# Idle-time identity transposes on the tensor engine before attention and before the expert phase

A Trainium2 kernel in raw Bass, reviewed for correctness before it was run.

## The reference

~~~python
import numpy as np
import jax
import jax.numpy as jnp
def _softmax(x, axis=-1):
    return jax.nn.softmax(x, axis=axis)
def _gelu(x):
    return jax.nn.gelu(x, approximate=True)
def _silu(x):
    return jax.nn.silu(x)
def _sigmoid(x):
    return jax.nn.sigmoid(x)
def _layernorm(x, axis=-1, eps=1e-05):
    m = jnp.mean(x, axis=axis, keepdims=True)
    v = jnp.var(x, axis=axis, keepdims=True)
    return (x - m) / jnp.sqrt(v + eps)
def _scatter_add(tgt, idx, src, axis=0):
    return tgt.at[idx].add(src)
def _segment_sum(src, seg, n):
    return jax.ops.segment_sum(src, seg, n)
kernel_name = 'mk_lm_tower_d1_tok_ids1024_r4_413bc0'
def setup_inputs(seed: int=0):
    np.random.seed(seed)
    _w = jnp.asarray
    def _rec_inputs():
        import jax
        import jax.numpy as jnp
        _rk = jax.random.key(seed)
        x = jax.random.randint(jax.random.fold_in(_rk, 1), (8, 512), 0, 500, jnp.int32)
        return x
    x = _rec_inputs()
    def _L0_tok_setup():
        import jax, jax.numpy as jnp
        import numpy as np
        DIM = 256
        MAX_SEQ_LEN = 500
        KERNEL = 31
        B, N = (32, 500)
        key = jax.random.key(seed)
        k1, k2, k3, k4 = jax.random.split(key, 4)
        x = jax.random.randint(k1, (B, N), 0, MAX_SEQ_LEN)
        embed_table = jax.random.normal(k2, (MAX_SEQ_LEN, DIM), dtype=jnp.float32)
        bound = 1.0 / np.sqrt(KERNEL)
        conv_w = jax.random.uniform(k3, (DIM, 1, KERNEL), minval=-bound, maxval=bound, dtype=jnp.float32)
        conv_b = jax.random.uniform(k4, (DIM,), minval=-bound, maxval=bound, dtype=jnp.float32)
        return {'x': x, 'embed_table': embed_table, 'conv_w': conv_w, 'conv_b': conv_b}
    _L0_tok_all = _L0_tok_setup()
    _L0_tok_in = {k: v for k, v in _L0_tok_all.items() if k in ('embed_table', 'conv_w', 'conv_b')}
    del _L0_tok_all
    def _L0_attn_setup():
        import jax, jax.numpy as jnp
        import numpy as np
        HEADS = 16
        DIM_HEAD = 64
        SCALE = DIM_HEAD ** (-0.5)
        key = jax.random.key(seed)
        k1, k2, k3 = jax.random.split(key, 3)
        B, N, D = (4, 2048, 256)
        inner = HEADS * DIM_HEAD
        x = jax.random.normal(k1, (B, N, D), dtype=jnp.float32)
        w_qkv = jax.random.normal(k2, (D, 3 * inner), dtype=jnp.float32) * D ** (-0.5)
        w_out = jax.random.normal(k3, (inner, D), dtype=jnp.float32) * inner ** (-0.5)
        b_out = jnp.zeros((D,), dtype=jnp.float32)
        return {'x': x, 'w_qkv': w_qkv, 'w_out': w_out, 'b_out': b_out}
    _L0_attn_all = _L0_attn_setup()
    _L0_attn_in = {k: v for k, v in _L0_attn_all.items() if k in ('w_qkv', 'w_out', 'b_out')}
    del _L0_attn_all
    def _L0_ffn_setup():
        import jax, jax.numpy as jnp
        import numpy as np
        N_EMBD = 256
        EXPERT_SIZES = [(4, 256), (4, 512)]
        TOP_K = 2
        B, S = (1, 512)
        WIDTHS = []
        for count, size in EXPERT_SIZES:
            WIDTHS += [size] * count
        OFFSETS = np.concatenate([[0], np.cumsum(WIDTHS)]).astype(np.int64)
        E = len(WIDTHS)
        TOTAL_W = int(OFFSETS[-1])
        MAX_W = max(WIDTHS)
        def _stack_experts(w1, w2):
            W1e, W2e = ([], [])
            for e in range(E):
                off, wd = (int(OFFSETS[e]), WIDTHS[e])
                pad = MAX_W - wd
                W1e.append(jnp.pad(w1[:, off:off + wd], ((0, 0), (0, pad))))
                W2e.append(jnp.pad(w2[off:off + wd, :], ((0, pad), (0, 0))))
            return (jnp.stack(W1e), jnp.stack(W2e))
        key = jax.random.key(seed)
        k1, k2, k3, k4 = jax.random.split(key, 4)
        x = jax.random.normal(k1, (B, S, N_EMBD), jnp.float32)
        router_w = jax.random.normal(k2, (E, N_EMBD), jnp.float32) * 0.02
        w1 = jax.random.truncated_normal(k3, -3.0, 3.0, (N_EMBD, TOTAL_W), jnp.float32) * 0.02
        w2 = jax.random.truncated_normal(k4, -3.0, 3.0, (TOTAL_W, N_EMBD), jnp.float32) * 0.02
        return {'x': x, 'router_w': router_w, 'w1': w1, 'w2': w2}
    _L0_ffn_all = _L0_ffn_setup()
    _L0_ffn_in = {k: v for k, v in _L0_ffn_all.items() if k in ('router_w', 'w1', 'w2')}
    del _L0_ffn_all
    return {'x': x, 'L0_tok_embed_table': _L0_tok_in['embed_table'], 'L0_tok_conv_w': _L0_tok_in['conv_w'], 'L0_tok_conv_b': _L0_tok_in['conv_b'], 'L0_attn_w_qkv': _L0_attn_in['w_qkv'], 'L0_attn_w_out': _L0_attn_in['w_out'], 'L0_attn_b_out': _L0_attn_in['b_out'], 'L0_ffn_router_w': _L0_ffn_in['router_w'], 'L0_ffn_w1': _L0_ffn_in['w1'], 'L0_ffn_w2': _L0_ffn_in['w2']}
def reference(x, L0_tok_embed_table, L0_tok_conv_w, L0_tok_conv_b, L0_attn_w_qkv, L0_attn_w_out, L0_attn_b_out, L0_ffn_router_w, L0_ffn_w1, L0_ffn_w2):
    import jax
    import jax.numpy as jnp
    def _L0_tok_ref(x, embed_table, conv_w, conv_b):
        import jax, jax.numpy as jnp
        import numpy as np
        DIM = 256
        MAX_SEQ_LEN = 500
        KERNEL = 31
        B, N = (32, 500)
        y = embed_table[x]
        y = jnp.transpose(y, (0, 2, 1))
        y = jax.lax.conv_general_dilated(y, conv_w, window_strides=(1,), padding='SAME', dimension_numbers=('NCH', 'OIH', 'NCH'), feature_group_count=DIM)
        y = y + conv_b[None, :, None]
        return jnp.transpose(y, (0, 2, 1))
    def _L0_attn_ref(x, w_qkv, w_out, b_out):
        import jax, jax.numpy as jnp
        import numpy as np
        HEADS = 16
        DIM_HEAD = 64
        SCALE = DIM_HEAD ** (-0.5)
        B, N, D = x.shape
        h, d = (HEADS, DIM_HEAD)
        qkv = x @ w_qkv
        q, k, v = jnp.split(qkv, 3, axis=-1)
        def to_heads(t):
            return t.reshape(B, N, h, d).transpose(0, 2, 1, 3).reshape(B * h, N, d)
        q, k, v = map(to_heads, (q, k, v))
        q = jax.nn.softmax(q * SCALE, axis=-1)
        k = jax.nn.softmax(k, axis=-2)
        context = jnp.einsum('bnd,bne->bde', q, k)
        out = jnp.einsum('bde,bnd->bne', context, v)
        out = out.reshape(B, h, N, d).transpose(0, 2, 1, 3).reshape(B, N, h * d)
        return out @ w_out + b_out
    def _L0_ffn_ref(x, router_w, w1, w2):
        import jax, jax.numpy as jnp
        import numpy as np
        N_EMBD = 256
        EXPERT_SIZES = [(4, 256), (4, 512)]
        TOP_K = 2
        B, S = (1, 512)
        WIDTHS = []
        for count, size in EXPERT_SIZES:
            WIDTHS += [size] * count
        OFFSETS = np.concatenate([[0], np.cumsum(WIDTHS)]).astype(np.int64)
        E = len(WIDTHS)
        TOTAL_W = int(OFFSETS[-1])
        MAX_W = max(WIDTHS)
        def _stack_experts(w1, w2):
            W1e, W2e = ([], [])
            for e in range(E):
                off, wd = (int(OFFSETS[e]), WIDTHS[e])
                pad = MAX_W - wd
                W1e.append(jnp.pad(w1[:, off:off + wd], ((0, 0), (0, pad))))
                W2e.append(jnp.pad(w2[off:off + wd, :], ((0, pad), (0, 0))))
            return (jnp.stack(W1e), jnp.stack(W2e))
        b, s, d = x.shape
        xf = x.reshape(-1, d)
        logits = xf @ router_w.T
        probs = jax.nn.sigmoid(logits.astype(jnp.float32))
        topw, sel = jax.lax.top_k(probs, TOP_K)
        topw = topw / (topw.sum(-1, keepdims=True) + 1e-20)
        topw = topw.astype(x.dtype)
        onehot = sel[:, :, None] == jnp.arange(E)[None, None, :]
        combine = jnp.sum(topw[:, :, None] * onehot, axis=1)
        W1e, W2e = _stack_experts(w1, w2)
        h = jnp.einsum('td,edw->tew', xf, W1e)
        h = jnp.square(jax.nn.relu(h))
        y = jnp.einsum('tew,ewd->ted', h, W2e)
        out = jnp.einsum('ted,te->td', y, combine)
        return out.reshape(b, s, d)
    h = _L0_tok_ref(x, L0_tok_embed_table, L0_tok_conv_w, L0_tok_conv_b)
    h = h + _L0_attn_ref(_layernorm(h, axis=-1), L0_attn_w_qkv, L0_attn_w_out, L0_attn_b_out)
    h = h + _L0_ffn_ref(_layernorm(h, axis=-1), L0_ffn_router_w, L0_ffn_w1, L0_ffn_w2)
    return h
_drawn_inputs = setup_inputs
def setup_inputs(seed=0):
    import zlib
    import numpy as np
    out = dict(_drawn_inputs(seed))
    spreads = {'L0_attn_b_out': (0.0, 0.1)}
    factors = {}
    for name, (base, spread) in spreads.items():
        noise = np.random.default_rng([zlib.crc32(name.encode()), seed]).standard_normal(out[name].shape)
        drawn = base * np.exp(spread * noise) if base else spread * noise
        out[name] = jnp.asarray(drawn.astype(out[name].dtype))
    for name, factor in factors.items():
        out[name] = (out[name] * factor).astype(out[name].dtype)
    return out
~~~

## The kernel before

This version passed the check below.

Parts that the change does not touch are left out, as marked.

~~~python
from contextlib import ExitStack
from dataclasses import dataclass
from typing import Callable
import concourse.bass as bass
from concourse import mybir
F32 = mybir.dt.float32
F32R = mybir.dt.float32r
BF16 = mybir.dt.bfloat16
I32 = mybir.dt.int32
U32 = mybir.dt.uint32
ALU = mybir.AluOpType
ACT = mybir.ActivationFunctionType
AX = mybir.AxisListType.X
P = 128
BATCHES, SEQ, DIM = 8, 512, 256
TOKENS = BATCHES * SEQ
TAPS = 31
PAD = TAPS // 2
HEADS, DH = 16, 64
INNER = HEADS * DH
SCALE = DH ** -0.5
EPS = 1e-5
BLK = 32
CG = P // BLK
NBLK = SEQ // BLK
GROUPS = DIM // CG
SETS = GROUPS // 4
WIN = 2 * BLK
PITCH = 64
KC = DIM // P
TT = SEQ // P
PAIRS = INNER // P
COLS = P // TT
VOCAB = 500
VC = -(-VOCAB // P)
PICKED = 10
GATHERED = BLK - PICKED
EXPERTS = 8
NARROW_W, MAXW = 256, 512
WIDTHS = [NARROW_W] * 4 + [MAXW] * 4
NARROW = sum(w == NARROW_W for w in WIDTHS)
WIDE = EXPERTS - NARROW
FC = MAXW // P
TOPK = 2
QROWS = TOKENS + P
FILLER_ROW = EXPERTS * QROWS
ROW = DIM + 2
TILES = TOKENS * TOPK // P + EXPERTS - 1
AHEAD = 2
SLOTS = 8
TABLE = -(-TILES // SLOTS) * SLOTS
FILLERS = TABLE - TOKENS * TOPK // P
TURN = 2
RING = 4
TOTAL_W = sum(WIDTHS)
@dataclass
class Programs:
    sync: Callable
    gpsimd: Callable
    scalar: Callable
    vector: Callable
    tensor: Callable
    queued: object = None
    stored: object = None
class Batch:
    def __init__(self, n, par, half):
        self.n, self.par, self.half = n, par, half
    def nth(self, per, k):
        return self.n * per + k
    def is_first(self, count):
        return self.n < count
class Dispatch:
    def __init__(self, sbuf, sem):
        self.filler = sbuf("filler", [P, ROW])
        self.filler_at = sbuf("filler_at", [P, FILLERS, 2], I32)
        self.count = sbuf("count", [P, EXPERTS])
        self.count_i = sbuf("count_i", [P, EXPERTS], I32)
        self.tiles = sbuf("tiles", [P, EXPERTS])
        self.upto = sbuf("upto", [P, EXPERTS, EXPERTS])
        self.end = sbuf("end", [P, EXPERTS])
        self.end_i = sbuf("end_i", [P, EXPERTS], I32)
        self.tile_no = sbuf("tile_no", [1, TABLE])
        self.row_of = sbuf("row_of", [1, TABLE], I32)
        self.word_of = sbuf("word_of", [1, TABLE // SLOTS], I32)
        self.apart = sbuf("apart", [1, TABLE], I32)
        self.consts, self.filler_ready, self.ends_ready, self.filled, self.chain, self.ready = (sem(n) for n in (
            "table_consts", "filler_ready", "ends_ready", "filled", "table_chain", "table_ready"))
def wait_apart(engine, sem, value, passed):
    engine.wait_ge(sem, value)
    engine.sem_inc(passed, 1)
def unless_none(fn):
    def part(b, *args):
        if b is not None:
            fn(b, *args)
    return part
def head_at(a, r):
    return 4 * (a // 2) + 2 * r + a % 2
def on_all(vector):
    return vector.partition_broadcast(P)
def tower(nc, x, embeddings, conv_w, conv_b, w_qkv, w_out, b_out, router_w, w1, w2, out):
    top = ExitStack()
    with top:
        bank = [top.enter_context(nc.psum_tensor(f"bank{i}", [P, 512], F32)) for i in range(8)]
        def sem(name):
            return top.enter_context(nc.semaphore(name))
        def sbuf(stack, name, shape, dt=F32):
            return stack.enter_context(nc.sbuf_tensor(name, shape, dt))
        taps_d = nc.dram_tensor("taps_d", [DIM + 1, PITCH], F32).ap()
        h_d = nc.dram_tensor("h_d", [TOKENS, DIM], F32).ap()
        queue_d = nc.dram_tensor("queue_d", [FILLER_ROW + FILLERS * P, ROW], F32).ap()
        ident = sbuf(top, "ident", [P, P])
        base = sbuf(top, "base", [P, EXPERTS])
        base0 = sbuf(top, "base0", [P, EXPERTS])
        store = sbuf(top, "store", [P, 3, TOTAL_W])
        table = Dispatch(lambda *args: sbuf(top, *args), sem)
        w1_first = sbuf(top, "w1_first", [P, 2, EXPERTS * MAXW], F32R)
        wqk_hi, wqk_lo = (w1_first[:, n].rearrange("p (k n) -> p k n", k=KC) for n in range(2))
        with ExitStack() as early:
            second_half = sbuf(early, "second_half", [P, 2 * EXPERTS * MAXW])[:]
        w1_second = sbuf(top, "w1_second", [P, 2, EXPERTS * MAXW], F32R)
        w1_parts = (w1_first, w1_second)
        w1_hi_ready, w1_lo_ready, w1_zero = (sem(n) for n in ("w1_hi_ready", "w1_lo_ready", "w1_zero"))
        h_stored = sem("h_stored")
        loaded = [sem(f"loaded{i}") for i in range(2)]
        raw_in = [sem(f"raw_in{n}") for n in range(4)]
        with ExitStack() as attn_ctx:
            wv_t = sbuf(attn_ctx, "wv_t", [P, PAIRS, DIM])
            wo = sbuf(attn_ctx, "wo", [P, PAIRS, DIM])
            bo_all = sbuf(attn_ctx, "bo_all", [P, DIM])
            h_in = sbuf(attn_ctx, "h_in", [P, 2, TT, DIM])
            rw_t = sbuf(attn_ctx, "rw_t", [P, KC, COLS])
            with ExitStack() as conv_ctx:
                convolve(nc, conv_ctx, sem, bank, ident, x, embeddings, conv_w, conv_b, w_qkv, w_out, b_out,
                         taps_d, store, h_in, loaded, router_w, rw_t, second_half, wqk_hi, wqk_lo, wv_t, wo, bo_all)
            with ExitStack() as ctx:
                attending = attend(nc, ctx, sem, bank, ident, base, base0, rw_t, w1, w2, h_d, store, h_in, loaded, h_stored, raw_in,
                       table, queue_d, out, second_half, wqk_hi, wqk_lo, wv_t, wo, bo_all,
                       w1_parts, w1_hi_ready, w1_lo_ready, w1_zero)
        with ExitStack() as ctx:
            expert_work = experts(nc, ctx, sem, bank, ident, store, raw_in, table, queue_d, out, w1_parts, w1_lo_ready,
                                  w1_zero, attending.queued, attending.stored)
            with nc.Block() as block:
                @block.sync
                def _(sp):
                    attending.sync(sp)
                    expert_work.sync(sp)
                @block.gpsimd
                def _(pool):
                    attending.gpsimd(pool)
                    expert_work.gpsimd(pool)
                @block.scalar
                def _(act):
                    attending.scalar(act)
                    expert_work.scalar(act)
                @block.vector
                def _(dve):
                    attending.vector(dve)
                    expert_work.vector(dve)
                @block.tensor
                def _(pe):
                    attending.tensor(pe)
                    expert_work.tensor(pe)
def convolve(nc, ctx, sem, bank, ident, x, embeddings, conv_w, conv_b, w_qkv, w_out, b_out,
             taps_d, store, h_in, loaded, router_w, rw_t, second_half, wqk_hi, wqk_lo, wv_t, wo, bo_all):
    def sbuf(name, shape, dt=F32):
        return ctx.enter_context(nc.sbuf_tensor(name, shape, dt))
    ids = sbuf("ids", [P, BLK], I32)
    rows = second_half.rearrange("p (i c) -> p i c", c=DIM)
    turned = sbuf("turned", [P, 4, 4, NBLK + 1, BATCHES])
    taps = sbuf("taps", [P, KC, TAPS])
    padded = sbuf("padded", [P, KC, PITCH])
# ... lines 172 to 200 left out
    def load_windows(eng, q):
        width = 16 * PITCH
        src = bass.AP(taps_d.tensor, 16 * q * PITCH, [[1, BLK], [GROUPS * PITCH, CG], [1, width]])
        eng.dma_start(windows[:, 16 * q:16 * q + 16, :].rearrange("p g w -> p (g w)"), src
                      ).then_inc(windows_in[q], 16)
# ... lines 206 to 211 left out
    with nc.Block() as block:
# ... lines 213 to 241 left out
        def _(pool):
            nc.gpsimd.memset(ident[:], 0.0).then_inc(ident_zero, 1)
            pool.wait_ge(ident_zero, 1)
            nc.gpsimd.affine_select(out=ident[:], in_=ident[:], compare_op=ALU.not_equal, fill=1.0, base=0,
                                    pattern=[[-1, P]], channel_multiplier=1).then_inc(ident_ready, 1)
            nc.gpsimd.iota(word_no[:], [[P, VC]], base=0, channel_multiplier=1,
# ... lines 248 to 287 left out
        def _(dve):
# ... lines 289 to 294 left out
            dve.wait_ge(ident_ready, 1)
            nc.vector.tensor_reduce(same_ch[:], ident[:].rearrange("p (i c) -> p c i", c=CG), AX, ALU.add
                                    ).then_inc(masks_ready, 1)
            nc.vector.tensor_reduce(tail_rows[:], ident[:, P - CG * PAD:P], AX, ALU.add).then_inc(masks_ready, 1)
            nc.vector.tensor_reduce(head_rows[:], ident[:, 0:P - CG * PAD], AX, ALU.add).then_inc(masks_ready, 1)
            dve.wait_ge(masks_ready, 3)
            def take_hot(n):
# ... lines 302 to 348 left out
            for s in range(SETS):
                if s + 2 < SETS:
                    take_turned(s + 2)
                add_bias(s)
        @block.tensor
        def _(pe):
            def turn(s):
# ... lines 356 to 359 left out
                for g in range(4):
                    last = nc.tensor.transpose(bank[s % 4][:, P * g:P * g + P],
                                               rows.rearrange("p i (c g) -> p g (i c)", c=CG)[:, 4 * s + g],
                                               ident[:])
                last.then_inc(rows_turned, 1)
            def conv(s):
# ... lines 366 to 371 left out
                for g in range(4):
                    o = bank[4 + s % 4][:, P * g:P * g + P]
                    cols = turned[:, s % 4, g].rearrange("p s b -> p (s b)")
                    m = banded[:, (s // 4) % 2, 4 * (s % 4) + g]
                    nc.tensor.matmul(o, cols[:, 0:P], m[:, :, BLK:WIN], start=True, stop=False)
                    last = nc.tensor.matmul(o, cols[:, BATCHES:BATCHES + P], m[:, :, 0:BLK],
                                            start=False, stop=True)
                last.then_inc(conv_done, 1)
            def spread(n):
                if n >= 2:
                    pe.wait_ge(hot_ready, n - 1)
                i = GATHERED + n
                nc.tensor.matmul(bank[5 + n % 2][:, 0:P], ids_f[:, i:i + 1].to_broadcast([P, P]), ident[:],
                                 start=True, stop=True).then_inc(ids_spread, 1)
            def pick(n):
# ... lines 387 to 389 left out
                for k in range(VC):
                    last = nc.tensor.matmul(bank[7 if n % 2 else 4][:, 0:DIM], hot[:, n % 2, k], words[:, k],
                                            start=(k == 0), stop=(k == VC - 1))
                last.then_inc(picked_psum, 1)
# ... lines 394 to 403 left out
            for n in range(4):
                for a in range(2):
                    for k in range(KC):
                        last = nc.tensor.transpose(bank[n][:, 256 * a + P * k:256 * a + P * k + P],
                                                   wv[:, k, P * (2 * n + a):P * (2 * n + a) + P], ident[:])
                last.then_inc(wv_turned, 1)
            pe.wait_ge(rw_in, 16)
            pe.wait_ge(picked, PICKED)
            for k in range(KC):
                last = nc.tensor.transpose(bank[4][:, EXPERTS * k:EXPERTS * k + EXPERTS], rw[:, P * k:P * k + P],
                                           ident[0:EXPERTS, 0:EXPERTS])
            last.then_inc(rw_turned, 1)
            pe.wait_ge(gathered, 16 * GATHERED)
# ... lines 417 to 429 left out
def stored_h(store, b):
    return store[b::BATCHES].rearrange("p a n -> p (a n)")[:, 0:BLK * DIM]
def store_h(sp, h_d, store, b):
    return sp.dma_start(h_d.rearrange("(b s o) c -> s b (o c)", b=BATCHES, o=BLK)[:, b], stored_h(store, b))
def piece(store, n, dst):
    r = store[:, n % 3]
# ... lines 436 to 446 left out
def attend(nc, ctx, sem, bank, ident, base, base0, rw_t, w1, w2, h_d, store, h_in, loaded, h_stored, raw_in,
           table, queue_d, out, second_half, wqk_hi, wqk_lo, wv_t, wo, bo_all,
           w1_parts, w1_hi_ready, w1_lo_ready, w1_zero):
    def sbuf(name, shape, dt=F32):
        return ctx.enter_context(nc.sbuf_tensor(name, shape, dt))
# ... lines 452 to 478 left out
    logits_t = x2_t[:, 0, 0:P]
    row = sbuf("row", [P, TT, TOPK, ROW])
    prob = sbuf("prob", [P, TT, EXPERTS])
    best = sbuf("best", [P, TT, 8])
    best_at = sbuf("best_at", [P, TT, 8], U32)
    best_atf = sbuf("best_atf", [P, TOPK, TT])
    top_sum = sbuf("top_sum", [P, TT])
    which = sbuf("which", [P, TOPK * TT, EXPERTS])
    counted = sbuf("counted", [P, TT * EXPERTS], BF16)
    place = sbuf("place", [P, TT, EXPERTS])
    placed = sbuf("placed", [P, TOPK * TT, EXPERTS])
    slotf = sbuf("slotf", [P, TOPK * TT])
    slot = sbuf("slot", [P, TOPK * TT], U32)
    before = sbuf("before", [P, P], BF16)
    every = sbuf("every", [P, P], BF16)
# ... lines 494 to 507 left out
    stats2_ready, var2_ready, rstd2_ready, row_ready, x2t_ready = (
        sem(n) for n in ("stats2_ready", "var2_ready", "rstd2_ready", "row_ready", "x2t_ready"))
    prob_exp_ready, counted_ready, rank_psum, slots_ready, queued = (
        sem(n) for n in ("prob_exp_ready", "counted_ready", "rank_psum", "slots_ready", "queued"))
    route_chain, logits_psum, logits_ready, dve_passed, pool_passed, pe_passed = (
        sem(n) for n in ("route_chain", "logits_psum", "logits_ready", "dve_passed", "pool_passed", "pe_passed"))
    QK_USES, Q_UNITS, TAIL_USES = 2 + 2 * TT + PAIRS, 2 * TT, 12
    LN_LINKS, Q_LINKS, TAIL_LINKS, BEST_LINKS, ROUTE_LINKS = 1, 2 * Q_UNITS, 2, 6, 15
# ... lines 516 to 521 left out
    def steps(engine, step):
        batches = [Batch(n, n % 2, n // 2) for n in range(BATCHES)]
        def at(n):
            return batches[n] if 0 <= n < BATCHES else None
        for n in range(-1, BATCHES + 2):
            step(at(n), at(n - 1), at(n + 1), at(n - 2))
    def sync(sp):
        @unless_none
        def load(b):
            if b.is_first(2):
                if b.n == 1:
                    for later in range(2, BATCHES):
                        store_h(sp, h_d, store, later).then_inc(h_stored, 16)
                return
            sp.wait_ge(xn_ready, b.nth(1, -1))
            sp.wait_ge(res_ready, b.nth(1, -1))
            if b.is_first(3):
                sp.wait_ge(h_stored, 16 * (BATCHES - 2))
                for par in range(2):
                    sp.wait_ge(loaded[par], 16)
# ... lines 542 to 568 left out
    def gpsimd(pool):
# ... lines 570 to 627 left out
        def enqueue(b):
            wait_apart(pool, slots_ready, b.nth(1, 1), pool_passed)
            for c in range(TOPK):
                for t in range(TT):
                    pool.indirect_dma_start(
                        out=queue_d, in_=row[:, t, c, :], in_offset=None,
                        out_offset=bass.IndirectOffsetOnAxis(ap=slot[:, TT * c + t:TT * c + t + 1], axis=0)
                    ).then_inc(queued, 16)
        @unless_none
        def w1_pads(last):
            pool.wait_ge(qk_psum, BATCHES * QK_USES)
            pool.wait_ge(tail_psum, last.nth(TAIL_USES, 2))
            for kk in range(KC):
# ... lines 641 to 660 left out
    def scalar(act):
# ... lines 662 to 704 left out
        def w1_high(last, kk):
            act.wait_ge(raw_in[kk], 16)
            act.wait_ge(qk_psum, BATCHES * QK_USES)
            act.wait_ge(tail_psum, last.nth(TAIL_USES, 2))
            for src, dst in piece(store, kk, w1_parts[kk][:, 0]):
# ... lines 710 to 751 left out
    def vector(dve):
# ... lines 753 to 838 left out
        def ln2_apply(b):
            dve.wait_ge(rstd2_ready, b.nth(1, 1))
            if not (b.is_first(1)):
                dve.wait_ge(queued, b.nth(16 * TOPK * TT, 0))
            for t in range(TT):
                last = nc.vector.tensor_scalar(row[:, t, :, 0:DIM],
                                               res[:, b.par, t].unsqueeze(1).to_broadcast([P, TOPK, DIM]),
                                               mean_var2[:, t, 0:1], rstd2[:, t:t + 1], ALU.subtract, ALU.mult)
            last.then_inc(row_ready, 1)
        @unless_none
        def route_best(b):
# ... lines 850 to 861 left out
            then(last)
            then(nc.vector.tensor_copy(best_atf[:], best_at[:, :, 0:TOPK].rearrange("p t c -> p c t")))
            full = [P, TOPK * TT, EXPERTS]
            then(nc.vector.tensor_tensor(
                which[:], expert_no[:].unsqueeze(1).to_broadcast(full),
# ... lines 867 to 871 left out
        def route_slots(b):
# ... lines 873 to 883 left out
            then(nc.vector.reciprocal(top_sum[:], top_sum[:]))
            nc.vector.tensor_tensor(row[:, :, :, DIM], best[:, :, 0:TOPK],
                                    top_sum[:].unsqueeze(2).to_broadcast([P, TT, TOPK]), ALU.mult)
            then(nc.vector.tensor_copy(row[:].bitcast(I32)[:, :, :, DIM + 1],
                                       token_no[:].unsqueeze(2).to_broadcast([P, TT, TOPK])))
            then(nc.vector.tensor_scalar(token_no[:], token_no[:], float(SEQ), None, ALU.add))
            for c in range(TOPK):
                last = nc.vector.tensor_tensor(placed[:, TT * c:TT * c + TT], which[:, TT * c:TT * c + TT],
                                               place[:], ALU.mult)
# ... lines 893 to 936 left out
                w1_low(prev, 1)
            k_max(b, 4)
            k_max(b, 5)
            ln_apply(nxt)
            k_max(b, 6)
            k_max(b, 7)
            xt_low(nxt, 0)
            xt_low(nxt, 1)
        steps(dve, step)
        n = [0]
        def chained(ins):
            n[0] += 1
            ins.then_inc(table.chain, 1)
            dve.wait_ge(table.chain, n[0])
        space, at = x2_t[:].rearrange("p k n -> p (k n)"), [0]
        def taken(rows, n):
            at[0] += n
            return space[0:rows, at[0] - n:at[0]]
        passed = taken(1, TABLE * EXPERTS).rearrange("p (t e) -> p t e", e=EXPERTS)
        upto_tiles = taken(P, EXPERTS * EXPERTS).rearrange("p (t e) -> p t e", e=EXPERTS)
        expert_f, start_f, differs = (taken(1, TABLE) for _ in range(3))
        word2, word4 = taken(1, TABLE // 2), taken(1, TABLE // 4)
        chained(nc.vector.tensor_copy(table.end_i[:], base[:]))
        chained(nc.vector.tensor_tensor(table.count[:], base[:], base0[:], ALU.subtract))
        chained(nc.vector.tensor_scalar(table.count[:], table.count[:], float(P - 1), None, ALU.add))
        chained(nc.vector.tensor_copy(table.count_i[:], table.count[:]))
        nc.vector.tensor_scalar(table.count_i[:], table.count_i[:], 7, None, ALU.logical_shift_right
                                ).then_inc(table.ends_ready, 1)
        dve.wait_ge(table.ends_ready, 1)
        chained(nc.vector.tensor_copy(table.tiles[:], table.count_i[:]))
        dve.wait_ge(table.consts, 4)
        chained(nc.vector.tensor_tensor(upto_tiles, table.upto[:], table.tiles[:].unsqueeze(1).to_broadcast(
            [P, EXPERTS, EXPERTS]), ALU.mult))
        chained(nc.vector.tensor_reduce(table.end[:], upto_tiles, AX, ALU.add))
        full = [1, TABLE, EXPERTS]
        chained(nc.vector.tensor_tensor(passed, table.end[0:1].unsqueeze(1).to_broadcast(full),
                                     table.tile_no[:].unsqueeze(2).to_broadcast(full), ALU.is_le))
        chained(nc.vector.tensor_reduce(expert_f, passed, AX, ALU.add))
        chained(nc.vector.tensor_tensor(passed, passed, table.tiles[0:1].unsqueeze(1).to_broadcast(full),
                                        ALU.mult))
        chained(nc.vector.tensor_reduce(start_f, passed, AX, ALU.add))
        chained(nc.vector.tensor_tensor(start_f, table.tile_no[:], start_f, ALU.subtract))
        chained(nc.vector.tensor_scalar(start_f, start_f, float(P), None, ALU.mult))
        chained(nc.vector.scalar_tensor_tensor(out=start_f, in0=expert_f, scalar=float(QROWS), in1=start_f,
                                            op0=ALU.mult, op1=ALU.add))
        chained(nc.vector.tensor_copy(table.row_of[:], start_f))
        chained(nc.vector.memset(differs[:, 0:1], 0.0))
        chained(nc.vector.tensor_tensor(differs[:, 1:], expert_f[:, 1:], expert_f[:, 0:TABLE - 1], ALU.not_equal))
        chained(nc.vector.tensor_scalar(table.apart[:], differs, 16.0, None, ALU.mult))
        chained(nc.vector.tensor_scalar(expert_f, expert_f, float(EXPERTS - 1), None, ALU.min))
        pairs = expert_f.rearrange("p (n u) -> p n u", u=2)
        chained(nc.vector.scalar_tensor_tensor(out=word2, in0=pairs[:, :, 1], scalar=float(EXPERTS),
                                               in1=pairs[:, :, 0], op0=ALU.mult, op1=ALU.add))
        pairs = word2.rearrange("p (n u) -> p n u", u=2)
        chained(nc.vector.scalar_tensor_tensor(out=word4, in0=pairs[:, :, 1], scalar=float(EXPERTS ** 2),
                                               in1=pairs[:, :, 0], op0=ALU.mult, op1=ALU.add))
        pairs = word4.rearrange("p (n u) -> p n u", u=2)
        nc.vector.scalar_tensor_tensor(out=table.word_of[:], in0=pairs[:, :, 1], scalar=float(EXPERTS ** 4),
                                       in1=pairs[:, :, 0], op0=ALU.mult, op1=ALU.add).then_inc(table.ready, 1)
    def tensor(pe):
        pe.wait_ge(consts_pool, 9)
        def first(b):
            return b.is_first(1)
        def qk_free(b, use):
            prev = use - 3
            if prev < 0:
                if first(b):
                    return
                pe.wait_ge(k_exp_ready, b.nth(PAIRS, prev + 1))
            elif prev < 2:
                pe.wait_ge(xt_lo_ready, b.nth(KC, prev + 1))
            elif prev < 2 + Q_UNITS:
                pe.wait_ge(q_shifted, b.nth(Q_UNITS, prev - 1))
            else:
                pe.wait_ge(k_exp_ready, b.nth(PAIRS, prev - 9))
        TAIL_READS = [(ctx_ready, 2, 1), (ctx_ready, 2, 2), (g_ready, 4, 1), (g_ready, 4, 2),
                      (g_ready, 4, 3), (g_ready, 4, 4), (m_lo_ready, 1, 1), (res_added, 2, 1),
                      (res_added, 2, 2), (x2t_ready, 2, 1), (x2t_ready, 2, 2),
                      (route_chain, ROUTE_LINKS, BEST_LINKS + 2)]
        def tail_free(b, use):
            prev = use - 3
            if prev < 0 and first(b):
                return
            done, per, n = TAIL_READS[prev % TAIL_USES]
            pe.wait_ge(done, b.nth(per, n if prev >= 0 else n - per))
        @unless_none
        def xt(b, kk):
            pe.wait_ge(xn_ready, b.nth(1, 1))
            qk_free(b, kk)
            for t in range(TT):
                last = nc.tensor.transpose(qk_bank(kk)[:, P * t:P * t + P], xn[:, t, P * kk:P * kk + P], ident[:])
            last.then_inc(qk_psum, 1)
        def split_product(o, pairs):
            n = 0
            for lh, ll, rh, rl in pairs:
                for a, c in ((lh, rh), (lh, rl), (ll, rh)):
                    n += 1
                    last = nc.tensor.matmul(o, a, c, start=(n == 1), stop=(n == 3 * len(pairs)))
            return last
        @unless_none
        def q_unit(b, u):
            if u == 0:
                pe.wait_ge(xt_hi_ready, b.nth(KC, KC))
                pe.wait_ge(xt_lo_ready, b.nth(KC, KC))
            qk_free(b, 2 + u)
            t, c = P * (u // 2), 512 * (u % 2)
            split_product(qk_bank(2 + u)[:], [
                (xt_hi[:, b.par, kk, t:t + P], xt_lo[:, b.par, kk, t:t + P],
                 wqk_hi[:, kk, c:c + 512], wqk_lo[:, kk, c:c + 512]) for kk in range(KC)]
            ).then_inc(qk_psum, 1)
        @unless_none
        def k_unit(b, c):
            qk_free(b, 10 + c)
            w = slice(INNER + P * c, INNER + P * c + P)
            split_product(qk_bank(10 + c)[:], [
                (wqk_hi[:, kk, w], wqk_lo[:, kk, w], xt_hi[:, b.par, kk], xt_lo[:, b.par, kk])
                for kk in range(KC)]).then_inc(qk_psum, 1)
        @unless_none
        def k_turn(b, c):
            pe.wait_ge(k_exp_ready, b.nth(PAIRS, c + 1))
            if c >= 2 or not first(b):
                pe.wait_ge(k_ready, b.nth(PAIRS, c - 1))
            for t in range(TT):
                last = nc.tensor.transpose(k_bank(c)[:, P * t:P * t + P], k_exps[:, c % 2, P * t:P * t + P],
                                           ident[:])
            last.then_inc(k_psum, 1)
        @unless_none
        def context_of(b, n):
# ... lines 1065 to 1067 left out
            for a in range(4):
                for t in range(TT):
                    for r in range(2):
                        c, d = P * (4 * n + a) + DH * r, DH * head_at(4 * n + a, r)
                        last = nc.tensor.matmul(
                            tail_bank(n)[DH * r:DH * r + DH, DH * a:DH * a + DH], k[:, t, c:c + DH],
                            q[:, b.par, t, d:d + DH], start=(t == 0), stop=(t == TT - 1),
# ... lines 1075 to 1077 left out
        def g_of(b, n):
# ... lines 1079 to 1082 left out
            for i in range(2):
                for x in range(2):
                    for r in range(2):
                        a = 4 * n + 2 * i + x
                        last = nc.tensor.matmul(
                            tail_bank(2 + 2 * n + r)[DH * x:DH * x + DH, DIM * i:DIM * i + DIM],
                            context[DH * r:DH * r + DH, a], wo[DH * r:DH * r + DH, a], start=True, stop=True,
# ... lines 1090 to 1092 left out
        def m_of(b):
            pe.wait_ge(g_ready, b.nth(4, 4))
            tail_free(b, 6)
            for kk in range(KC):
                for a in range(PAIRS):
                    last = nc.tensor.matmul(tail_bank(6)[:, DIM * kk:DIM * kk + DIM],
                                            wv_t[:, a, P * kk:P * kk + P], g[:, a],
                                            start=(a == 0), stop=(a == PAIRS - 1))
# ... lines 1101 to 1114 left out
        def x2_turn(b):
            pe.wait_ge(row_ready, b.nth(1, 1))
            for kk in range(KC):
                tail_free(b, 9 + kk)
                for t in range(TT):
                    last = nc.tensor.transpose(tail_bank(9 + kk)[:, P * t:P * t + P],
                                               row[:, t, 0, P * kk:P * kk + P], ident[:])
                last.then_inc(tail_psum, 1)
        @unless_none
        def router(b):
            pe.wait_ge(x2t_ready, b.nth(KC, KC))
            tail_free(b, 11)
            for kk in range(KC):
                for t in range(TT):
                    last = nc.tensor.matmul(tail_bank(11)[COLS * t:COLS * t + COLS, 2 * P:3 * P], rw_t[:, kk],
                                            x2_t[:, kk, P * t:P * t + P], start=(kk == 0), stop=(kk == KC - 1),
                                            tile_position=(0, COLS * t))
            last.then_inc(logits_psum, 1)
        @unless_none
        def router_turn(b):
            pe.wait_ge(logits_ready, b.nth(1, 1))
            nc.tensor.transpose(tail_bank(11)[:, 0:P], logits_t, ident[:]).then_inc(tail_psum, 1)
        @unless_none
        def ranks(b):
            pe.wait_ge(counted_ready, b.nth(1, 1))
            for t in range(TT + 1):
                o = tail_bank(11)[:, P + EXPERTS * t:P + EXPERTS * t + EXPERTS]
                terms = [(every, s) for s in range(t)] + [(before, t)] * (t < TT)
                for n, (a, s) in enumerate(terms):
                    last = nc.tensor.matmul(o, a[:], counted[:, EXPERTS * s:EXPERTS * s + EXPERTS],
                                            start=(n == 0), stop=(n == len(terms) - 1))
            last.then_inc(rank_psum, 1)
# ... lines 1147 to 1183 left out
        steps(pe, step)
    return Programs(sync, gpsimd, scalar, vector, tensor, queued, stored)
def experts(nc, ctx, sem, bank, ident, store, raw_in, table, queue_d, out, w1_parts, w1_lo_ready, w1_zero, queued, stored):
    def sbuf(name, shape, dt=F32):
        return ctx.enter_context(nc.sbuf_tensor(name, shape, dt))
# ... lines 1189 to 1209 left out
    def attention_left(engine):
        for s in stored:
            engine.wait_ge(s, 16 * BATCHES // 2)
    def need(engine, s, value):
        if value > 0:
# ... lines 1215 to 1228 left out
    def sync(sp):
# ... lines 1230 to 1248 left out
        first_rows = [row_at(j) for j in range(SLOTS)]
        sp.wait_ge(queued, 16 * TOPK * TT * BATCHES)
        for j in range(SLOTS):
            load(j, first_rows[j])
# ... lines 1253 to 1345 left out
        w2_low(2)
        w2_low(3)
        x_low(0, 0)
        x_low(1, 1)
        dve.wait_ge(table.ready, 1)
        all_turns(dve, step)
    def tensor(pe):
        def x_turn(j, u, slot, turn):
            need(pe, rows_in[slot], (turn + 1) * 16)
            need(pe, x_lo_ready, j - 1)
            for k in range(KC):
                last = nc.tensor.transpose(bank[u % 2][:, P * k:P * k + P], rows[:, slot, P * k:P * k + P],
                                           ident[:])
            last.then_inc(x_turned, 1)
        def split_product(o, pairs, parts):
            n = 0
            for lh, ll, rh, rl in pairs:
                for a, c in ((lh, rh), (lh, rl), (ll, rh)):
                    n += 1
                    last = nc.tensor.matmul(o, a, c, start=(n == 1), stop=(n == parts))
            return last
        def up(j, u, e, width):
            need(pe, x_lo_ready, j + 1)
            need(pe, act_ready, j - 1)
            w = bass.ds(e * MAXW, width)
            split_product(bank[2 + u % 2][:, 0:width], [
                (x_hi[:, u % 2, P * k:P * k + P], x_lo[:, u % 2, P * k:P * k + P], w1_parts[k][:, 0, w],
                 w1_parts[k][:, 1, w])
                for k in range(KC)], 3 * KC).then_inc(up_done, 1)
        def act_turn(j, u, width):
            need(pe, act_ready, j + 1)
            need(pe, a_lo_ready, j - 1)
            for f in range(width // P):
                last = nc.tensor.transpose(bank[4 + u % 2][:, P * f:P * f + P], act_w[:, u % 2, P * f:P * f + P],
                                           ident[:])
            last.then_inc(act_turned, 1)
        def down(j, u, e, width):
            chunks = width // P
            need(pe, a_lo_ready, j + 1)
            need(pe, y_ready, j - 1)
            hi, lo = (w[:].rearrange("p c n -> p (c n)") for w in (w2_hi, w2_lo))
            at = [bass.ds(e * (FC * DIM) + f * DIM, DIM) for f in range(chunks)]
            split_product(bank[6 + u % 2][:, 0:DIM], [
                (a_hi[:, u % 2, P * f:P * f + P], a_lo[:, u % 2, P * f:P * f + P], hi[:, at[f]], lo[:, at[f]])
                for f in range(chunks)], 3 * chunks).then_inc(down_done, 1)
        def expert_at(words, j):
            return (words[j // SLOTS] >> (3 * (j % SLOTS))) & (EXPERTS - 1)
        def step(words, turn, u, width):
            j = turn * SLOTS + u
            if j < TILES:
                up(j, u, expert_at(words, j), width)
            if j + AHEAD < TILES:
                x_turn(j + AHEAD, u, (u + AHEAD) % SLOTS, turn + (u + AHEAD) // SLOTS)
            if 1 <= j <= TILES:
                act_turn(j - 1, u + 1, width)
            if j == 2:
                pe.wait_ge(w2_lo_ready, 2)
                pe.wait_ge(pads_zero, 2)
            if 2 <= j <= TILES + 1:
                down(j - 2, u, expert_at(words, j - 2), width)
        x_turn(0, 0, 0, 0)
        x_turn(1, 1, 1, 0)
        pe.wait_ge(table.ready, 1)
        pe.wait_ge(w1_lo_ready, KC)
        pe.wait_ge(w1_zero, 2 * KC)
        all_turns(pe, step)
    return Programs(sync, gpsimd, scalar, vector, tensor)
_INS = ['x', 'L0_tok_embed_table', 'L0_tok_conv_w', 'L0_tok_conv_b', 'L0_attn_w_qkv', 'L0_attn_w_out',
        'L0_attn_b_out', 'L0_ffn_router_w', 'L0_ffn_w1', 'L0_ffn_w2']
def kernel(**inputs):
    import numpy as np
    import concourse.bacc as bacc
    from concourse.bass_utils import run_bass_kernel_spmd
    nc = bacc.Bacc("TRN2", target_bir_lowering=False, num_devices=1)
    arrays, args = {}, []
    for name in _INS:
        a = np.ascontiguousarray(inputs[name])
        if name == "x":
            a = np.concatenate([a[:, SEQ - PAD:], a[:, :SEQ - PAD]], axis=1)
            a = np.ascontiguousarray(a.reshape(BATCHES, NBLK, BLK).transpose(1, 0, 2).reshape(P, BLK))
        arrays[f"in_{name}"] = a
        args.append(nc.dram_tensor(f"in_{name}", a.shape, mybir.dt.from_np(a.dtype), kind="ExternalInput").ap())
    out = nc.dram_tensor("out", (TOKENS + P, DIM), F32, kind="ExternalOutput").ap()
    tower(nc, *args, out)
    r = run_bass_kernel_spmd(nc, [arrays], core_ids=[0])
    return r.results[0]["out"][:TOKENS].reshape(BATCHES, SEQ, DIM)
~~~

## The change

The tensor engine runs at half clock until it has been busy for a few microseconds, and it drops back after an idle window. The change adds `keep_busy`, which issues transposes of `ident` into `bank[7]` whose result nobody reads. It runs 40 of them while attention's constants are still being built. It runs 28 more just before the expert phase, started when the routing DMAs are almost done, so that the first real matmuls of each phase find a warm array.

~~~diff
--- before.py
+++ after.py
@@ -94,8 +94,11 @@
             fn(b, *args)
     return part
 def head_at(a, r):
     return 4 * (a // 2) + 2 * r + a % 2
+def keep_busy(nc, bank, ident, times):
+    for _ in range(times):
+        nc.tensor.transpose(bank[7][:, 0:P], ident[:], ident[:])
 def on_all(vector):
     return vector.partition_broadcast(P)
 def tower(nc, x, embeddings, conv_w, conv_b, w_qkv, w_out, b_out, router_w, w1, w2, out):
     top = ExitStack()
@@ -993,8 +996,9 @@
         pairs = word4.rearrange("p (n u) -> p n u", u=2)
         nc.vector.scalar_tensor_tensor(out=table.word_of[:], in0=pairs[:, :, 1], scalar=float(EXPERTS ** 4),
                                        in1=pairs[:, :, 0], op0=ALU.mult, op1=ALU.add).then_inc(table.ready, 1)
     def tensor(pe):
+        keep_busy(nc, bank, ident, 40)
         pe.wait_ge(consts_pool, 9)
         def first(b):
             return b.is_first(1)
         def qk_free(b, use):
@@ -1402,8 +1406,10 @@
                 pe.wait_ge(w2_lo_ready, 2)
                 pe.wait_ge(pads_zero, 2)
             if 2 <= j <= TILES + 1:
                 down(j - 2, u, expert_at(words, j - 2), width)
+        pe.wait_ge(queued, 16 * (TOPK * TT * BATCHES - 2))
+        keep_busy(nc, bank, ident, 28)
         x_turn(0, 0, 0, 0)
         x_turn(1, 1, 1, 0)
         pe.wait_ge(table.ready, 1)
         pe.wait_ge(w1_lo_ready, KC)
~~~

## The check

The check is the build for the chip, then a run in the instruction-level simulator with its race detector on. The run must end, and the outputs must be finite and agree with the reference within bounds. The ways it can end:

A. it passes
B. a data race: two accesses to the same memory (SBUF, PSUM or DRAM) that nothing orders, a PSUM bank conflict among them
C. a semaphore race: a wait that different increments can meet, or an increment or clear that is not ordered with a wait and can change what the wait sees
D. deadlock or hang: instructions wait on each other for ever, whether the build finds the cycle, the simulator stops, or the run times out
E. NaN or inf turns up in an output or on the way
F. wrong values: finite, but they differ from the reference by more than the check allows
G. a read of memory that was never written or still holds another tile's data, or an access out of bounds
H. the build refuses the kernel: no space, an operand or instruction that the hardware rules do not allow, or a check of the builder such as low-precision accumulation
I. the chip stops the program with an error

## The review, before the run

**What is added.** There are two bursts of fp32 transposes into `bank[7][:, 0:P]`, and one new wait on the tensor queue: `pe.wait_ge(queued, 16 * (TOPK * TT * BATCHES - 2))`.

**Build and operands.** `transpose(bank[7][:, 0:P], ident[:], ident[:])` is 128x128 fp32 into 512 bytes per partition of one bank. It has the same form as the kernel's other transposes. `bank`, `ident` and `queued` are in scope in both functions. Safe.

**First burst, `ident`.** It is filled in the convolution block and was already read there by transposes. The burst precedes `consts_pool`, but nothing shown rewrites `ident` in attention. Safe.

**First burst, `bank[7]`.** Convolution used it for `pick` and for `conv` with `s % 4 == 3`. The convolution block ends before attention starts. Attention already relies on that boundary. Later PE writes follow in PE order, and matmuls complete in order. Real groups reopen the bank with `start=True`. Safe.

**Second burst, `bank[7]`.** The counts (three qk banks, two k banks, three tail banks) suggest `bank[7]` is a tail bank, perhaps the one holding logits and ranks.
- `TAIL_READS` ends with `(route_chain, ROUTE_LINKS, BEST_LINKS + 2)`, so DVE's reads of that bank finish at link 8 of 15.
- `slots_ready`, then `enqueue`, then `queued` come after that. Any value above 896 needs a DMA of the last batch, so the last PSUM read is behind it.
- If `bank[7]` were a qk or k bank, its readers are ordered before the last ranks by PE's own waits.
- `down` reuses the bank later in PE order.

No data race found.

**Deadlock.** PE has issued all attention work by then. The last `enqueue` needs `slots_ready` from DVE, which needs only earlier PE results. The total reaches 64 × 16 = 1024, above the 992 asked for. Safe.

**Numerics.** Nobody reads the burst's output before it is overwritten, and `ident` is finite. Safe.

**The wait itself, the place of least trust.** `enqueue` issues `TOPK * TT` = 8 indirect DMAs per batch. No wait stands between them, and each does `.then_inc(queued, 16)`.
- Batches are kept apart. `ln2_apply` waits `queued >= 128 n` before rewriting `row`, and `enqueue` waits for `slots_ready`, so 896 = 7 × 128 is a definite state.
- The new threshold is 992 = 896 + 96, which is six of the last eight DMAs.
- All eight can be in flight at once, and any six of them can supply the 96. That gives 28 different sets.
- The Trainium skill's page "DMA: Bandwidth & Descriptors" says that DMAs on one queue are not ordered in completion and that in-flight transfers should not share a semaphore for partial counts.

The rest of the kernel keeps this rule wherever it shows.
- `rows_in[slot]`, `loaded[par]`, `raw_in[kk]`, `windows_in[q]` and the `stored` list split concurrent transfers over several semaphores.
- Shared counters are awaited at totals: `16 * GATHERED`, `16 * (BATCHES - 2)`, and `16 * TOPK * TT * BATCHES` on this very semaphore in `sync`.

The new line is the only visible wait that stops inside a group of unordered DMA increments. The burst needs no data from `queue_d`, so the values would be right on a chip. A detector that requires each wait to be met by a determined set of increments would still refuse it.

It passes only if the detector treats the Pool queue as completing in order, or ignores waits that guard no data. Full count, or the batch boundary 896, would remove the ambiguity.

Chances: A 0.29, B 0.05, C 0.60, D 0.02, E 0.01, F 0.01, G 0.01, H 0.01, I 0.00.

Forecast: C

## The result

The version failed with a semaphore race.

~~~text
SemaphoreRace: PE (I-12741) waits for semaphore $191 queued >= 992, which can be met by Pool (I-3763) (incremented it to 912), Pool (I-3766) (incremented it to 928), Pool (I-3769) (incremented it to 944), Pool (I-3772) (incremented it to 960), Pool (I-3775) (incremented it to 976), Pool (I-3778) (incremented it to 992) and also by Pool (I-3769) (incremented it to 944), Pool (I-3772) (incremented it to 960), Pool (I-3775) (incremented it to 976), Pool (I-3778) (incremented it to 992), Pool (I-3781) (incremented it to 1008), Pool (I-3784) (incremented it to 1024): on hardware the wait may pass after either.
~~~

## The repair

A later version passed the same check. Against the failing version:

~~~diff
--- before.py
+++ after.py
@@ -1401,23 +1401,22 @@
             if j + AHEAD < TILES:
                 x_turn(j + AHEAD, u, (u + AHEAD) % SLOTS, turn + (u + AHEAD) // SLOTS)
             if 1 <= j <= TILES:
                 act_turn(j - 1, u + 1, width)
             if j == 2:
                 pe.wait_ge(w2_lo_ready, 2)
                 pe.wait_ge(pads_zero, 2)
             if 2 <= j <= TILES + 1:
                 down(j - 2, u, expert_at(words, j - 2), width)
-        pe.wait_ge(queued, 16 * (TOPK * TT * BATCHES - 2))
-        keep_busy(nc, bank, ident, 28)
+        pe.wait_ge(table.ready, 1)
+        keep_busy(nc, bank, ident, 76)
         x_turn(0, 0, 0, 0)
         x_turn(1, 1, 1, 0)
-        pe.wait_ge(table.ready, 1)
         pe.wait_ge(w1_lo_ready, KC)
         pe.wait_ge(w1_zero, 2 * KC)
         all_turns(pe, step)
     return Programs(sync, gpsimd, scalar, vector, tensor)
 _INS = ['x', 'L0_tok_embed_table', 'L0_tok_conv_w', 'L0_tok_conv_b', 'L0_attn_w_qkv', 'L0_attn_w_out',
         'L0_attn_b_out', 'L0_ffn_router_w', 'L0_ffn_w1', 'L0_ffn_w2']
 def kernel(**inputs):
     import numpy as np
     import concourse.bacc as bacc
~~~

## Why

**The fault.** The new line in `experts.tensor` is `pe.wait_ge(queued, 16 * (TOPK * TT * BATCHES - 2))`. With `TOPK = 2`, `TT = 4` and `BATCHES = 8` it waits for 16 × 62 = 992.

The increments come from `enqueue`. For each batch it issues `TOPK * TT` = 8 indirect DMAs from the Pool queue, each with `.then_inc(queued, 16)`, and no wait stands between them. One batch adds 128.

Batches are kept apart. `ln2_apply` does `dve.wait_ge(queued, b.nth(16 * TOPK * TT, 0))`, which is 896 for the last batch. The last `enqueue` then waits for that batch's `slots_ready`. So the first seven batches are complete at 896 before the last eight DMAs start.

Counted in whole DMAs, 16 at a time, the value 992 needs six of those eight after 896. Issue order gives them 912, 928, 944, 960, 976, 992, 1008 and 1024. The message lists exactly these eight: I-3763 (912) is the first DMA of the last batch and I-3784 (1024) is the eighth. It offers two sets that meet the wait, the first six (I-3763 to I-3778) and the last six (I-3769 to I-3784). Nothing orders the DMAs' completions, so the wait does not determine which of them have landed.

**The repair.** The line that removes the fault is the deletion of the wait on 992. Its replacement, `pe.wait_ge(table.ready, 1)`, has a single producer in the code shown: the last `scalar_tensor_tensor` of the table chain in `attend.vector`. In that code only one increment can meet it. This cures the fault, because no wait shown is left in the middle of an unordered group.

The replacement also preserves an order. The table chain follows `steps(dve, step)` in the vector queue, so the burst into `bank[7]` still starts after the vector engine's routing work for the last batch.

Moving `table.ready` ahead of the two `x_turn` calls makes no cycle in the lines shown. The vector engine raises it before it reaches `x_low(0, 0)` and `x_low(1, 1)`, which come later in its queue.

**What has nothing to do with it.** The change from 28 to 76 transposes only alters the length of the burst. The first burst, `keep_busy(nc, bank, ident, 40)`, stays in the passing version, and so does the choice of `bank[7]`.

**Not settled.** No run shows the full count 1024 in this place; it would meet the rule too (not run). The failing run stopped at this message, so it shows nothing about the old placement beyond it. The passing run shows the repaired version is free of other faults under this check. Whether the bursts warm the array is not shown.

## On a chip

Probably only the checker objects here: the wait guards a burst whose result nobody reads, and the real reads in `x_turn` wait on `rows_in[slot]`, whose loads follow the full `queued` count in `sync`. On trn2 the ambiguity itself is real, since the Trainium skill's page "DMA: Bandwidth & Descriptors" says an intermediate semaphore value does not tell which bytes have landed; a wait of this form that guarded data could let stale bytes through. This rests on the code shown and that page, not on a chip run.

## The review in hindsight

The forecast was right, and the cause was named. The deciding step was to count the threshold against the group: "992 = 896 + 96, which is six of the last eight DMAs", followed by "any six of them can supply the 96". The tool printed two of those sets.

There is a gap in the closing advice, which is right about the ambiguity: "Full count, or the batch boundary 896, would remove the ambiguity." The review's own safety argument for `bank[7]` was that any value above 896 needs a DMA of the last batch, and so lies behind the vector engine's last PSUM read. A wait for exactly 896 loses that argument. It is met before the last batch's `row` is even written, because `ln2_apply` waits for it. If `bank[7]` is the tail bank of logits and ranks, as the review suspected, the burst, which writes columns 0 to 127, could then write that bank while the ranks in it, from column 128 on, are still being read, which is a bank conflict. The bank assignment is not shown, so this stays conditional (not run). The full count, or `table.ready` as in the repair, keeps both properties.

## What to carry to other kernels

When a wait is added on a semaphore that several DMAs in flight share, check that its threshold is a total or a boundary that other waits have already closed, never a count inside the group. The check applies even when the wait only starts work whose result is thrown away. To mark a point in time, prefer a semaphore with one producer at that point, and confirm that the new wait still orders every buffer and PSUM bank the following code writes.
